# A change to a kernel

A Trainium2 kernel in raw Bass. Each change is traced through the code before it is run; then its result is given, and at the end why.

## The inputs

From the reference program:

~~~python
kernel_name = 'mk_vit_tower_cls_d1_tok_img768_r4_33856c'
~~~

The reference program's inputs, by name, type and shape:

~~~text
x: float32 [64, 224, 224, 3]
cls_tok: float32 [1, 1, 192]
L0_tok_W: float32 [3840, 192]
L0_tok_b: float32 [192]
L0_attn_ww1: float32 [2304, 192]
L0_attn_ww2: float32 [192, 768]
L0_attn_bb2: float32 [192]
L0_attn_sx1: float32 []
L0_attn_zx1: float32 []
L0_attn_sw1: float32 []
L0_attn_zw1: float32 []
L0_attn_sq: float32 []
L0_attn_zq: float32 []
L0_attn_sk: float32 []
L0_attn_zk: float32 []
L0_attn_sa: float32 []
L0_attn_za: float32 []
L0_attn_sv: float32 []
L0_attn_zv: float32 []
L0_attn_sx2: float32 []
L0_attn_zx2: float32 []
L0_attn_sw2: float32 []
L0_attn_zw2: float32 []
L0_ffn_w_in: float32 [1024, 192]
L0_ffn_g_in: float32 [192]
L0_ffn_w_out: float32 [192, 512]
L0_ffn_g_out: float32 [512]
~~~

## The kernel

This version passes the check below. Parts that the changes do not touch are left out, as marked.

~~~python
import concourse.bass as bass
from concourse import mybir
from contextlib import ExitStack
def vit_tower_kernel(nc, xt, w_tok, tok_b, cls_tok, w1t, w2t, bb2, quant, w_in_t, g_in, w_out_t, g_out,
                     h_res, x_int, z_row, out):
    fp32, bf16, i16, i32 = mybir.dt.float32, mybir.dt.bfloat16, mybir.dt.int16, mybir.dt.int32
    ALU = mybir.AluOpType
    ACT = mybir.ActivationFunctionType
    AX = mybir.AxisListType
    B, N, D = out.shape
    HEADS, DH = 12, 64
    INNER = HEADS * DH
    KH = D // 2
    TOK = [(0, 128), (128, N - 128)]
    R1 = N - 128
    GRID = 14
    KC = 6
    HB = B // 2
    HID = g_out.shape[0]
    PACK = 6
# ... lines 21 to 23 left out
    with ctx:
        def sb(name, shape, dt):
            return ctx.enter_context(nc.sbuf_tensor(name, shape, dt))
        def sem(name):
            return ctx.enter_context(nc.semaphore(name))
        def wait(eng, s, value):
            if isinstance(value, int) and value <= 0:
                return
            eng.wait_ge(s, value)
        def wait_apart(eng, s, value):
            wait(eng, s, value)
            if not isinstance(value, int):
                eng.sem_inc(s_apart[eng.engine], 1)
        psum = ctx.enter_context(nc.psum_tensor("psum", [128, 8, 512], fp32))
# ... lines 38 to 54 left out
        NR, NF, ND = KC * 5 * D, 4 * KC * D, 4 * D
        NX, NH = PACK * KC * 128, 2 * PACK * D
# ... lines 57 to 60 left out
        big = sb("big", [128, o_st + 3 * INNER], fp32)
        wraw = big[:, 0:NR].rearrange("p (a b c) -> p a b c", a=KC, b=5)
        weff = big[:, NR:NR + NF].rearrange("p (a b c) -> p a b c", a=4, b=KC)
        wmix = big[:, NR + NF:NR + NF + ND].rearrange("p (a b c) -> p a b c", a=2, b=2)
        xring = big[:, o_x:o_h].rearrange("p (a b) -> p a b", a=PACK)
        hb, hp = [big[:, o_h + k * NH:o_h + (k + 1) * NH].rearrange("p (a b c) -> p a b c", a=2, b=PACK)
# ... lines 67 to 71 left out
        rs = sb("rs", [128, 2, PACK], fp32)
        xi = big[:, o_xi:o_xb].bitcast(i16).rearrange("p (a b) -> p a b", a=PACK)
        xb = big[:, o_xb:o_st].bitcast(bf16).rearrange("p (a b c) -> p a b c", a=2, b=PACK)
# ... lines 75 to 77 left out
        w2b = sb("w2b", [128, KC, D], bf16)
        winb = sb("winb", [KH, 2, 2 * HID], bf16)
        woutb = sb("woutb", [128, 4, D], bf16)
        wsum = sb("wsum", [128, 2], fp32)
        wdeq = sb("wdeq", [128, 2], fp32)
        wsc = sb("wsc", [128, 2], fp32)
        NT16 = (N + 15) // 16 * 16
        xT = sb("xT", [128, 2, 2, 2, NT16], bf16)
        qki = sb("qki", [128, 6, 2, N], i16)
        qkb = sb("qkb", [128, 2, 12, 2, N + 1], bf16)
        vi = sb("vi", [128, 2, 2, INNER], i16)
        vb = sb("vb", [128, 3, 2, INNER], bf16)
        HN, NZ = HEADS * N, 224
        ex = big[:, 0:6 * HN].rearrange("p (i t h n) -> p i t h n", i=3, t=2, h=HEADS)
        zb = big[:, 6 * HN:8 * HN].rearrange("p (i h n) -> p i h n", i=2, h=HEADS)
        o_pt, n_pt = 8 * HN, 2 * HEADS * (N + 1)
# ... lines 94 to 98 left out
        pi = sb("pi", [128, 2, HEADS, N + 1], i16)
        oi = sb("oi", [128, 2, 6, N], i16)
        ob = sb("ob", [128, 6, N + 1], bf16)
        att = sb("att", [128, 2, 2, D], fp32)
# ... lines 103 to 109 stand in the diff
        s_weff0 = sem("weff_step")
        s_weffe = sem("weff_edge_step")
        s_stage_in = sem("stage_loaded")
        s_stage_free = sem("stage_used")
        s_wsum = sem("wsum_ready")
        s_wmean = sem("wmean_summed")
        s_x = [sem(f"x_loaded_{s}") for s in range(PACK)]
        s_emb = sem("embedding_summed")
        s_h = sem("h_ready")
        s_st = sem("stats_ready")
        s_mv = sem("mean_var_ready")
        s_ve = sem("var_eps_ready")
        s_rstd = sem("rstd_ready")
        s_rs = sem("rstd_over_s_ready")
# ... lines 124 to 130 stand in the diff
        evac = {k: sem(f"{k}_read") for k in ("qk", "v", "o", "y")}
        s_qkb = sem("qk_quantised")
        s_vb = sem("v_quantised")
        s_scores = sem("scores_summed")
# ... lines 135 to 146 left out
        s_t = {k: sem("ffn_" + k) for k in (
            "stats", "mean_var", "zc", "amax", "vareps", "x_rms", "step", "factors", "dequant", "xi",
# ... lines 149 to 153 left out
        s_wq = sem("weights_quantised")
        s_wdeq4 = sem("weight_scales_laid_out")
        s_wz = sem("w1_lower_rows_zeroed")
        s_wsc = sem("ternary_scale_step")
        s_t3o = [sem(f"ffn_stored_{p}") for p in range(2)]
        block = ctx.enter_context(nc.Block())
        INSIDE, TOP, BOTTOM, LEFT, RIGHT = 4, 1, 7, 3, 5
        CORNERS = [(0, 2), (6, 8)]
# ... lines 162 to 168 stand in the diff
        def weight_of(cls, chunk):
            quadrants = [(2 * chunk + half) // 3 for half in range(2)]
            hy, hxs = quadrants[0] // 2, [q % 2 for q in quadrants]
            row, col = cls // 3, cls % 3
            by_row = int((row == 0 and hy == 0) or (row == 2 and hy == 1))
            if col == 2 and chunk in MIXED:
                return wmix[:, MIXED.index(chunk), by_row, :]
            by_col = int((col == 0 and 0 in hxs) or (col == 2 and 1 in hxs))
            return weff[:, 2 * by_row + by_col, chunk, :]
        def folds():
            for c in range(KC):
                halves = [(2 * c + half) // 3 for half in range(2)]
                parts = [(0, 128)] if c not in MIXED else [(0, 64), (64, 128)]
                for (p0, p1), quadrant in zip(parts, halves):
                    hy, hx = quadrant // 2, quadrant % 2
                    by_none, by_col, by_row = [wraw[p0:p1, c, 1 + y + 2 * x, :]
                                               for y, x in ((hy, hx), (hy, 1 - hx), (1 - hy, hx))]
                    w = [weff[p0:p1, k, c, :] for k in range(4)]
                    mix = [wmix[p0:p1, MIXED.index(c), k, :] for k in range(2)] if c in MIXED else None
# ... lines 188 to 193 left out
                    yield both, wraw[p0:p1, c, 0, :], by_none
                    yield w[2], both, by_col
                    yield col, both, by_row
                    for dst, src in same:
                        yield dst, src, None
        FOLDS = len(list(folds()))
# ... lines 200 to 234 left out
        x_rows = x_int[0:B * N, :].rearrange("(b n) d -> b n d", b=B)
# ... lines 236 to 251 left out
        wdeq4 = sb("wdeq4", [128, 2, 2], fp32)
        MS, RMS, MAX, T_, A127, INV, S_, F_ = range(8)
        def val(which, par, k, rows, n=None):
            return pt[0:rows, (par, 1 - par)[which], k, which, 0:n]
        def pair_of(t):
            def pair(lag):
                if not isinstance(t, int):
# ... lines 259 to 271 left out
        def pair_rows(dram, j, rows, n):
            return dram[bass.ds(j * 256, rows * n), :].rearrange("(a p) d -> p a d", p=rows)
        def loads_of(j, par):
            return 16 * ((j - par) // 2 + 1) if isinstance(j, int) else 8 * (j - par) + 16
        def over_images(eng, step):
            for b in range(-2, B + 4):
                step(b, b % 2, b % 3)
        def dst_rows(dram, y, x, half, along_x):
            t0 = 1 + y * GRID + x
            img = dram[half * HB:(half + 1) * HB, :, :]
# ... lines 282 to 290 stand in the diff
            sp.dma_start(clsb[:, :], cls_tok.partition_broadcast(B)).then_inc(s_bias, 16)
            sp.wait_ge(s_stepp, 4)
            sp.dma_start(x_int[B * N:B * N + 16, :], vi[0:16, 0, 0, 0:XW].bitcast(bf16)).then_inc(s_xpad, 16)
            def load_pack(i, last=False):
                for s in range(2 if last else PACK):
# ... lines 296 to 314 stand in the diff
                if has_unit(b, -U1):
                    wait_apart(sp, s_zinv, b)
                    wait_apart(sp, s_zb, 48 * (b - 1))
                    for g in range(3):
                        sp.dma_start(z_row[g, :, :], zinv[g:128:32, 0:N]).then_inc(s_zrow, 16)
                    wait_apart(sp, s_zrow, 48 * b)
                    wait_apart(sp, s_pi, 2 * b - 4)
                    for g in range(3):
# ... lines 323 to 330 stand in the diff
            def pair_step(t, par):
                if at := pair_of(t)(0):
                    r, n = at
                    wait_apart(sp, s_t["zc"], t - 1)
                    sp.dma_start(tin[0:r, par, 0:n, :], pair_rows(h_att, t, r, n)).then_inc(s_t3[par], 16)
            over_pairs(sp, pair_step)
            for p in range(2):
# ... lines 338 to 379 stand in the diff
                kind, k, d = PIECES[n]
                if not exists(b, d):
                    return
                im, bank = b + d, bank_of(b, n)
                ip = im % 2
                act.wait_ge(full[kind], PER[kind] * im + k + 1)
                if kind == "qk":
                    if k == 0:
                        wait(act, s_qkb, b + 2)
                    act.activation(qki[:, k, :, :], psum[:, bank, 0:2 * N]
# ... lines 390 to 392 left out
                elif kind == "v":
                    t, half = k // 2, k % 2
                    r, W = TOK[t][1], INNER // 2
                    if k == 0:
                        wait(act, s_vb, im - 1)
                    act.activation(vi[0:r, ip, t, half * W:(half + 1) * W], psum[0:r, bank, 0:W], ACT.Copy,
                                   scale=factor[F_V]).then_inc(evac[kind], 1)
                elif kind == "y":
                    if im > 1:
                        wait(act, s_added[ip], added(im, ip))
                    act.activation(att[:, ip, :, :], psum[:, bank, 0:2 * D].rearrange("p (t d) -> p t d", t=2),
                                   ACT.Copy, scale=factor[F_Y]).then_inc(evac[kind], 1)
                else:
                    if k == 0:
                        wait(act, s_ob, im - 1)
                    act.activation(oi[:, ip, 2 * k:2 * k + 2, :], psum[:, bank, 0:2 * N]
# ... lines 409 to 415 left out
            def image_step(b, par, tri):
                n = 0
                for u in range(U1):
                    U = U1 * b + u
                    if exists(b, 0):
                        g, t, r = u // 2, u % 2, TOK[u % 2][1]
                        act.wait_ge(s_scores, U + 1)
                        wait(act, s_pi, 2 * b - 5 + t)
                        act.activation(ex[0:r, tri, t, 4 * g:4 * g + 4, :].rearrange("p (a h) n -> p a h n", a=2),
                                       psum[0:r, 2 * t:2 * t + 2, 0:2 * N]
                                       .rearrange("p a (h n) -> p a h n", h=2), ACT.Exp,
                                       scale=factor[F_EXP]).then_inc(s_exp, 1)
# ... lines 428 to 433 stand in the diff
                if at := pair(2):
                    r, n = at
                    act.wait_ge(s_t["xT_summed"], t - 1)
                    act.activation(zT3[:, par, 0:n, :, 0:r], psum[0:KH, 4, :].bitcast(i16)[:, 0:512]
                                   .rearrange("p (a c n) -> p a c n", a=2, c=2)[:, 0:n, :, 0:r], ACT.Copy)\
                       .then_inc(s_t["xT_read"], 1)
                if at := pair(5):
                    r, n = at
                    act.wait_ge(s_t["yT_summed"], t - 4)
                    act.activation(yT3[:, 0:n, :, 0:r], psum[:, 5, :].bitcast(i16)
                                   .rearrange("p (a c n) -> p a c n", a=2, c=4)[:, 0:n, :, 0:r], ACT.Copy)\
                       .then_inc(s_t["yT_read"], 1)
                if at := pair(3):
                    r, n = at
                    for a in range(n):
                        act.wait_ge(s_t["hid"], 2 * (t - 3) + a + 1)
                        act.wait_ge(s_t["dequant"], t - 2)
                        wait(act, s_t["y"], 2 * (t - 4) + a + 1)
                        act.activation(silu[0:r, a, :], psum[0:r, 2 * a + 1, :], ACT.Silu,
                                       scale=pt[0:r, oth, F_, 0, a:a + 1]).then_inc(s_t["silu"], 1)
                if at := pair(4):
                    r, n = at
                    act.wait_ge(s_t["factors"], t)
                    wait(act, s_t["yT_summed"], t - 5)
# ... lines 458 to 461 left out
                if at := pair(1):
                    r, n = at
                    act.wait_ge(s_t["factors"], t)
                    wait(act, s_t["xT_summed"], t - 2)
# ... lines 466 to 469 left out
                if at := pair(3):
                    r, n = at
                    for a in range(n):
                        act.wait_ge(s_t["y"], 2 * (t - 3) + a + 1)
                        if a == 0:
                            wait(act, s_t["yms"], t - 4)
                            wait(act, s_t["square"], t - 3)
# ... lines 477 to 487 left out
                if pair(4) or pair(6):
                    wait(act, s_t["o_ready"], min(t - 5, NPAIR) if isinstance(t, int) else t - 5)
# ... lines 490 to 495 left out
            for p in range(2):
                act.wait_ge(s_added[p], 32 * (B // 2))
            over_pairs(act, pair_step)
        @block.gpsimd
        def _(pool):
            nc.gpsimd.memset(ident[:, :], 0.0).then_inc(s_stepp, 1)
            nc.gpsimd.memset(ones[:, :], 1.0).then_inc(s_stepp, 1)
            nc.gpsimd.memset(neg_half[:, :], -0.5).then_inc(s_stepp, 1)
            nc.gpsimd.memset(vi[:, :, :, :], 0.0).then_inc(s_stepp, 1)
# ... lines 505 to 514 stand in the diff
                pool.wait_ge(s_weffe, count + 1)
            pool.wait_ge(s_bias, 80)
            pool.wait_ge(s_step, CONST_STEPS)
            def pack_factors(i, par, k, s0, s1, r):
                wait_apart(pool, s_mv, k + 1)
                nc.gpsimd.tensor_scalar(ve[0:r, s0:s1], mv[0:r, par, s0:s1, 1], LN_EPS, None, ALU.add)\
                    .then_inc(s_ve, 1)
                wait_apart(pool, s_ve, k + 1)
                nc.gpsimd.tensor_tensor(rstd[0:r, s0:s1], ve[0:r, s0:s1], neg_half[0:r, s0:s1], ALU.pow)\
                    .then_inc(s_rstd, 1)
                wait_apart(pool, s_rstd, k + 1)
# ... lines 526 to 532 stand in the diff
            for i in range(2):
                pack_factors(i, i, i, 0, PACK, 128)
            with pool.Fori(0, LAST // 2 - 1) as i:
                for par in range(2):
                    pack_factors(2 * i + 2 + par, par, 2 * i + 2 + par, 0, PACK, 128)
# ... lines 538 to 543 stand in the diff
                        pool.dma_start(h_res[bass.ds(b - 4, 1), t0:t0 + r, :].rearrange("a n d -> (a n) d"),
                                       att[0:r, par, t, :], accum_op=ALU.add).then_inc(s_added[par], 16)
            over_images(pool, image_step)
            def pair_step(t, par):
                pair, oth, g = pair_of(t), 1 - par, nc.gpsimd
                if at := pair(4):
# ... lines 550 to 552 left out
                    g.tensor_scalar(val(1, par, MS, r, n), val(1, par, T_, r, n), 1.0 / HID, RMS_EPS,
                                    ALU.mult, ALU.add).then_inc(s_t["yms"], 1)
# ... lines 555 to 557 left out
                if at := pair(0):
# ... lines 559 to 561 left out
                    g.tensor_scalar(val(0, par, MS, r, n), mv3[0:r, par, 0:n, 1], 1.0 + RMS_EPS,
                                    LN_EPS * RMS_EPS, ALU.mult, ALU.add).then_inc(s_t["vareps"], 1)
# ... lines 564 to 566 left out
                if at := pair(3):
                    r, n = at
                    for a in range(n):
                        pool.wait_ge(s_t["y"], 2 * (t - 3) + a + 1)
                        if a == 0:
                            wait(pool, s_t["yi"], t - 4)
                        g.tensor_tensor(yg[0:r, oth, a, :], yy[0:r, a, :], goutb[0:r, :], ALU.mult)\
                            .then_inc(s_t["yg"], 1)
            over_pairs(pool, pair_step)
# ... lines 576 to 586 stand in the diff
                ins.then_inc(s_step, 1)
                n[0] += 1
                dve.wait_ge(s_step, n[0])
            const(v.reciprocal(inv[:, :], sc[:, :]))
            const(v.tensor_copy(zi[:, :], sc[:, :]))
            const(v.tensor_copy(zr[:, :], zi[:, :]))
            const(v.tensor_scalar(lo[:, :], zr[:, :], -1.0, None, ALU.mult))
            const(v.tensor_scalar(hi[:, :], zr[:, :], -1.0, 15.0, ALU.mult, ALU.add))
            def col(t, k):
                return t[:, k:k + 1]
            const(v.tensor_tensor(col(prod, 0), col(sc, SX1), col(sc, SW1), ALU.mult))
            const(v.tensor_tensor(col(fac, F_Q), col(prod, 0), col(inv, SQ), ALU.mult))
            const(v.tensor_tensor(col(fac, F_K), col(prod, 0), col(inv, SK), ALU.mult))
            const(v.tensor_tensor(col(fac, F_V), col(prod, 0), col(inv, SV), ALU.mult))
            const(v.tensor_tensor(col(prod, 1), col(sc, SQ), col(sc, SK), ALU.mult))
            const(v.tensor_scalar(col(fac, F_EXP), col(prod, 1), float(DH) ** -0.5, None, ALU.mult))
            const(v.tensor_tensor(col(prod, 2), col(sc, SA), col(sc, SV), ALU.mult))
            const(v.tensor_tensor(col(fac, F_O), col(prod, 2), col(inv, SX2), ALU.mult))
            const(v.tensor_tensor(col(fac, F_Y), col(sc, SX2), col(sc, SW2), ALU.mult))
# ... lines 606 to 609 left out
            const(v.memset(qkb[:, :, :, :, N:N + 1], 0.0))
            const(v.memset(ob[:, :, N:N + 1], 0.0))
# ... lines 612 to 616 left out
            def clip(dst, src, s, r, which):
                return v.tensor_scalar(dst, src, lo[0:r, which:which + 1], hi[0:r, which:which + 1],
                                       ALU.max, ALU.min)
            def slot_stats(k, s, par, r, tile=None):
                if tile is None:
                    v.tensor_copy(hb[0:r, par, s, :], clsb[0:r, :]).then_inc(s_h, 1)
                else:
                    dve.wait_ge(s_emb, tile + 1)
                    v.tensor_tensor(hb[0:r, par, s, :], psum[0:r, s, 0:D], tokb[0:r, :], ALU.add).then_inc(s_h, 1)
                dve.wait_ge(s_h, k + 1)
                v.bn_stats(st[0:r, s, :], hb[0:r, par, s, :]).then_inc(s_st, 1)
            def quantise(i, par, k, s0, s1, r):
                dve.wait_ge(s_rs, k + 1)
                for s in range(s0, s1):
                    ins = v.tensor_scalar(xi[0:r, s, :], hb[0:r, par, s, :], mv[0:r, par, s, 0:1],
                                          rs[0:r, par, s:s + 1], ALU.subtract, ALU.mult)
# ... lines 633 to 639 stand in the diff
                if not isinstance(i, int) or i > 1:
                    dve.wait_ge(s_hp, i - 1)
                for s in range(PACK):
                    slot_stats(PACK * i + s, s, par, 128, PACK * i + s)
                wait_apart(dve, s_st, PACK * (i + 1))
                for s in range(PACK):
                    ins = v.bn_aggr(mv[:, par, s, :], st[:, s, :])
                ins.then_inc(s_mv, 1)
                if not isinstance(i, int) or i > 0:
                    quantise(i - 1, 1 - par, i - 1, 0, PACK, 128)
# ... lines 650 to 654 left out
            def quantise_weight(n, rows, cols, dst, scale, low, high):
                v.tensor_scalar(stage_i[0:rows, 0:cols], stage[0:rows, 0:cols], scale, None, ALU.mult)\
                    .then_inc(s_stage_free, 1)
                dve.wait_ge(s_stage_free, n + 1)
                v.tensor_scalar(dst, stage_i[0:rows, 0:cols], low, high, ALU.max, ALU.min).then_inc(s_wq, 1)
# ... lines 660 to 673 stand in the diff
                    dve.wait_ge(s_stage_in, 16 * ((0, 1, 2, 4).index(n_w) + 1))
                if n_w == 0:
                    quantise_weight(0, 128, 6 * INNER, w1b[:, :, :].rearrange("p c n -> p (c n)"),
                                    inv[:, SW1:SW1 + 1], lo[:, ZW1:ZW1 + 1], hi[:, ZW1:ZW1 + 1])
                    dve.wait_ge(s_wq, 1)
                    v.memset(w1b[64:128, 1, :], 0.0).then_inc(s_wz, 1)
                elif n_w == 1:
                    quantise_weight(1, 128, KC * D, w2b[:, :, :].rearrange("p c n -> p (c n)"),
                                    inv[:, SW2:SW2 + 1], lo[:, ZW2:ZW2 + 1], hi[:, ZW2:ZW2 + 1])
# ... lines 683 to 699 stand in the diff
            for s in range(2):
# ... lines 701 to 708 stand in the diff
                    r = TOK[t][1]
                    dve.wait_ge(s_pi, 2 * image + t + 1)
                    wait(dve, full["o"], 3 * (image - 1))
                    clip(pT[0:r, ip, t, :, 0:N], pi[0:r, t, :, 0:N], None, r, ZA).then_inc(s_pb, 1)
                def normalise(image, ip, it, t):
                    r = TOK[t][1]
                    dve.wait_ge(s_zb, 48 * (image + 1))
                    dve.wait_ge(s_exp, U1 * (image + 1))
                    wait(dve, s_pb, 2 * image + t - 1)
                    v.tensor_tensor(pi[0:r, t, :, 0:N], ex[0:r, it, t, :, :], zb[0:r, ip, :, :],
                                    ALU.mult).then_inc(s_pi, 1)
                def clip_qk(half):
                    e = pair_base(b)
                    dve.wait_ge(evac["qk"], 6 * (b + 3))
                    wait(dve, s_scores, U1 * (e - 2))
                    clip(qkb[:, e // 2 % 2, 6 * half:6 * half + 6, :, 0:N].rearrange("p c i n -> p (c i) n"),
                         qki[:, :, :, :].rearrange("p c i n -> p (c i) n"), None,
                         128, (ZQ, ZK)[half]).then_inc(s_qkb, 1)
                if has_unit(b, -3 * U1):
                    clip_probs(b - 3, nxt, 1)
                if has_unit(b, -U1):
                    dve.wait_ge(evac["v"], 4 * b)
                    wait(dve, full["o"], 3 * (b - 3))
                    clip(vb[:, (tri + 2) % 3, :, :], vi[:, nxt, :, :], None, 128, ZV).then_inc(s_vb, 1)
                    dve.wait_ge(s_zsum, b)
                    wait(dve, s_zti, b - 1)
                    v.transpose(zt[:, :, :].rearrange("p a b -> p (a b)"), psum[:, 4, 0:NZ]).then_inc(s_zt, 1)
                    dve.wait_ge(s_zt, b)
                    wait(dve, s_zinv, b - 1)
                    v.reciprocal(zti[:, :, 0:3], zt[:, :, 0:3]).then_inc(s_zti, 1)
                    dve.wait_ge(s_zti, b)
                    wait(dve, s_zrow, 48 * (b - 1))
                    v.transpose(zinv[:, :], zti[:, :, :].rearrange("p a b -> p (a b)")).then_inc(s_zinv, 1)
                if has_unit(b, -4 * U1):
                    dve.wait_ge(evac["o"], 3 * b - 9)
                    wait(dve, full["y"], b - 4)
                    clip(ob[:, :, 0:N], oi[:, par, :, :], None, 128, ZX2).then_inc(s_ob, 1)
# ... lines 746 to 753 left out
            for k in range(2):
                v.tensor_copy(wdeq4[:, k, :], wdeq[:, k:k + 1].to_broadcast([128, 2])).then_inc(s_wdeq4, 1)
            dve.wait_ge(s_wdeq4, 2)
            def pair_step(t, par):
                pair, oth = pair_of(t), 1 - par
                V = lambda k: pt[:, oth, k, :, :]
                step = s_t["step"]
                def factors(phase):
# ... lines 762 to 764 left out
                    if phase == 0:
# ... lines 766 to 771 left out
                        v.tensor_tensor(V(T_), V(RMS), V(MAX), ALU.mult).then_inc(step, 1)
                    elif phase == 1:
                        dve.wait_ge(step, 3 * t - 2)
                        v.tensor_scalar(V(A127), V(T_), Q_EPS, 1.0 / 127.0, ALU.max, ALU.mult).then_inc(step, 1)
                    elif phase == 2:
                        dve.wait_ge(step, 3 * t - 1)
                        v.reciprocal(V(INV), V(A127)).then_inc(step, 1)
                    elif phase == 3:
# ... lines 780 to 786 stand in the diff
                        if a == 0:
                            dve.wait_ge(s_t["mean_var"], t + 1)
                            wait(dve, s_t["xi"], t - 1)
                        ins = v.scalar_tensor_tensor(zc[0:r, par, a, :], tin[0:r, par, a, :],
                                                     mv3[0:r, par, a, 0:1], ginb[0:r, :],
                                                     ALU.subtract, ALU.mult)
# ... lines 793 to 800 left out
                if at := pair(4):
                    rr, nn = at
                    dve.wait_ge(s_t["yg"], 2 * (t - 4) + nn)
                    v.tensor_reduce(val(1, par, MAX, rr, nn), yg[0:rr, par, 0:nn, :], AX.X, ALU.max,
# ... lines 805 to 822 left out
                if at := pair(3):
                    rr, nn = at
                    for a in range(nn):
                        dve.wait_ge(s_t["silu"], 2 * (t - 3) + a + 1)
                        wait(dve, s_t["yg"], 2 * (t - 4) + a + 1)
                        if a == 0:
                            wait(dve, s_t["square"], t - 3)
                        v.scalar_tensor_tensor(yy[0:rr, a, :], psum[0:rr, 2 * a, :], pt[0:rr, oth, F_, 0, a:a + 1],
                                               silu[0:rr, a, :], ALU.mult, ALU.mult).then_inc(s_t["y"], 1)
# ... lines 832 to 834 left out
                if at := pair(5):
                    r, n = at
                    dve.wait_ge(s_t["o_summed"], t - 4)
                    dve.wait_ge(s_t["dequant"], t - 1)
                    dve.wait_ge(s_t3b[oth], loads_of(t - 5, oth))
                    if not isinstance(t, int) or t > 6:
                        dve.wait_ge(s_t3o[oth], loads_of(t - 7, oth))
                    for a in range(n):
                        ins = v.scalar_tensor_tensor(oo[0:r, oth, a, :], psum[0:r, 6, a * D:(a + 1) * D],
                                                     pt[0:r, par, F_, 1, a:a + 1], tres[0:r, oth, a, :],
                                                     ALU.mult, ALU.add)
# ... lines 846 to 848 left out
        def _(pe):
            mm = nc.tensor.matmul
            def tile(s, cls, p0, r):
                for c in range(KC):
                    last = mm(psum[p0:p0 + r, s, 0:D], xring[:, s, c * 128 + p0:c * 128 + p0 + r],
                              weight_of(cls, c), start=(c == 0), stop=(c == KC - 1))
                return last
            def pack(i, cls):
                for s in range(PACK):
# ... lines 858 to 865 stand in the diff
                pe.wait_ge(s_weffe, FOLDS)
                pack(P_IN + n, cls)
                if n % 2 == 1:
                    k = n // 2
                    rows = KH if k == 0 else 128
                    pe.wait_ge(s_wsum, k + 1)
                    mm(psum[:, 7, k:k + 1], ones[0:rows, :], wsum[0:rows, k:k + 1], start=True, stop=True)\
                        .then_inc(s_wmean, 1)
            for s, pair in enumerate(CORNERS):
                pe.wait_ge(s_x[s], 16 * N_PACKS)
                pe.wait_ge(s_h, PACK * (LAST - 1) + s + 1)
                for side, cls in enumerate(pair):
# ... lines 878 to 884 stand in the diff
                if kind == "qk":
                    ch = (6 * (b % 2) + k) * 128
                    return slice(0, 128), 2 * N, w1b[:, :, ch:ch + 128], xT[:, pair_base(b) // 2 % 2, :, :, 0:N]
                (t0, r), W, im = TOK[k // 2], INNER // 2, b + 1
                c0 = 2 * INNER + k % 2 * W
                return slice(0, r), W, xT[:, im // 2 % 2, :, im % 2, t0:t0 + r], w1b[:, :, c0:c0 + W]
            def projections(b, u):
# ... lines 892 to 895 left out
                for im in (pair_base(b), pair_base(b) + 1) if kind == "qk" else (b + 1,):
                    pe.wait_ge(s_xT[im % 4], 16 * (im // 4 + 1))
                for i, (bank, rows, n, left, right) in enumerate(pair):
                    if prior := before(b, FIRST[u] + i):
                        wait(pe, evac[prior[0]], prior[1])
                    for c in range(2):
                        last = mm(psum[rows, bank, 0:n], left[:, c], right[:, c], start=(c == 0), stop=(c == 1))
                    last.then_inc(full[kind], 1)
            def out_projection(b, n):
# ... lines 905 to 908 left out
                if prior := before(b, n):
                    wait(pe, evac[prior[0]], prior[1])
                pe.wait_ge(s_ob, im + 1)
                for t, (t0, r) in enumerate(TOK):
                    for c in range(6):
                        last = mm(psum[0:r, bank, t * D:(t + 1) * D], ob[:, c, t0:t0 + r], w2b[:, c, :],
                                  start=(c == 0), stop=(c == 5))
                last.then_inc(full[kind], 1)
            def weighted_values(b, tri, n):
# ... lines 918 to 921 left out
                if prior := before(b, n):
                    wait(pe, evac[prior[0]], prior[1])
                pe.wait_ge(s_pb, 2 * im + 2)
                pe.wait_ge(s_vb, im + 1)
                for c in range(2):
                    for t, r in ((0, 128), (1, R1)):
                        for i in range(2):
                            head, j = 4 * k + 2 * c + i, 4 * k + ORD.index(2 * c + i)
                            last = mm(psum[i * DH:(i + 1) * DH, bank, c * N:(c + 1) * N],
                                      vb[0:r, (tri + d) % 3, t, head * DH:(head + 1) * DH],
                                      pT[0:r, im % 2, t, j, 0:N], start=(t == 0), stop=(t == 1))
                last.then_inc(full[kind], 1)
            def scores(b, par, u):
                if exists(b, 1 if u == 5 else 0):
# ... lines 936 to 940 left out
                    wait(pe, s_exp, U1 * b + u)
                    for i in range(4):
                        head, po = 4 * (w // 2) + i, (i % 2) * DH
                        c = head // 2
                        last = mm(psum[0:r, 2 * (w % 2) + i % 2, (i // 2) * N:(i // 2 + 1) * N],
                                  qk[po:po + DH, 6 + c, t0:t0 + r], qk[po:po + DH, c, 0:N],
                                  start=True, stop=True)
                    last.then_inc(s_scores, 1)
            def sums(b, tri, u):
                for w in ((u - 2) % U1, (u - 1) % U1) if has_unit(b, u - 1) else ():
                    image, it, t, r = ((b, tri) if u else (b - 1, (tri + 2) % 3)) + (w % 2, TOK[w % 2][1])
                    pe.wait_ge(s_exp, U1 * image + w + 1)
                    if w == 0:
                        wait(pe, s_zt, image)
                    for j in range(4):
                        last = mm(psum[32 * j:32 * j + 32, 4, 0:N], sa_hot[0:r, w // 2, :],
                                  ex[0:r, it, t, 4 * (w // 2) + j, :], start=(w == 0), stop=(w == 5))
                    if w == 5:
                        last.then_inc(s_zsum, 1)
# ... lines 960 to 971 left out
            pe.wait_ge(evac["y"], B)
            def pair_step(t, par):
                pair, oth = pair_of(t), 1 - par
                if at := pair(3):
                    r, n = at
                    pe.wait_ge(s_t["xT_read"], t - 2)
                    for a in range(n):
                        wait(pe, s_t["y"], 2 * (t - 4) + a + 1)
                        for half in (1, 0):
                            for c in range(2):
                                last = mm(psum[0:r, 2 * a + half, :], zT3[:, oth, a, c, 0:r],
                                          winb[:, c, half * HID:(half + 1) * HID],
                                          start=(c == 0), stop=(c == 1))
                        last.then_inc(s_t["hid"], 1)
                if at := pair(2):
                    r, n = at
                    pe.wait_ge(s_t["xi"], t - 1)
                    wait(pe, s_t["xT_read"], t - 2)
                    dst = psum[0:KH, 4, :].bitcast(bf16)[:, 0:512].rearrange("p (a c n) -> p a c n", a=2, c=2)
                    for a in range(n):
                        for c in range(2):
                            last = nc.tensor.transpose(dst[:, a, c, 0:r], zi3[0:r, par, a, c * KH:(c + 1) * KH].bitcast(bf16),
                                                       ident[0:r, 0:r])
                    last.then_inc(s_t["xT_summed"], 1)
                if at := pair(5):
                    r, n = at
                    pe.wait_ge(s_t["yi"], t - 4)
                    wait(pe, s_t["yT_read"], t - 5)
                    dst = psum[:, 5, :].bitcast(bf16).rearrange("p (a c n) -> p a c n", a=2, c=4)
                    for a in range(n):
                        for c in range(4):
                            last = nc.tensor.transpose(dst[:, a, c, 0:r], yi3[0:r, oth, a, c * 128:(c + 1) * 128].bitcast(bf16),
                                                       ident[0:r, 0:r])
                    last.then_inc(s_t["yT_summed"], 1)
                if at := pair(5):
                    r, n = at
                    pe.wait_ge(s_t["yT_read"], t - 4)
                    wait(pe, s_t["o_ready"], t - 5)
                    for a in range(n):
                        for c in range(4):
# ... lines 1012 to 1017 stand in the diff
    import concourse.bacc as bacc
    from concourse.bass_utils import run_bass_kernel_spmd
    x = np.asarray(inputs["x"])
    B, IMG, _, C = x.shape
    P, G = 16, 14
    D = inputs["L0_tok_W"].shape[1]
    v = x.reshape(B, G, 2, P // 2, G, 2, P // 2, C).transpose(0, 1, 4, 2, 5, 3, 6, 7).reshape(B, G, G, 768)
    h = B // 2
    def along_x(y):
# ... lines 1027 to 1029 left out
    tiles = [along_x(y) for y in range(1, 13)] + [along_x(0), along_x(13), along_y(0), along_y(13)]
    tiles += [np.stack([v[:, y, 0], v[:, y, 13]]).reshape(1, 128, 768) for y in (0, 13)]
    xt = np.concatenate(tiles).reshape(98, 128, 6, 128).transpose(0, 3, 2, 1).reshape(98, 128, 768)
    w = np.asarray(inputs["L0_tok_W"]).reshape(2, P // 2, 2, P // 2, 5, C, D).transpose(0, 2, 1, 3, 5, 4, 6)
    w = w.reshape(6, 128, 5, D).transpose(1, 0, 2, 3)
# ... lines 1035 to 1040 left out
    arrays = {
        "xt": xt, "w_tok": w, "tok_b": inputs["L0_tok_b"], "cls_tok": np.asarray(inputs["cls_tok"]).reshape(D),
# ... lines 1043 to 1052 left out
    N = G * G + 1
    h_res = nc.dram_tensor("h_res", (B, N, D), mybir.dt.float32, kind="Internal").ap()
    x_int = nc.dram_tensor("x_int", (B * N + 16, 256), mybir.dt.bfloat16, kind="Internal").ap()
# ... lines 1056 to 1060 left out
~~~

## The check

Each version is built for the chip and then run in the instruction-level simulator with its race detector on. The run must end, and the outputs must be finite and agree with the reference within bounds. A version can fail by a data race, a semaphore race, a deadlock, NaN or inf, wrong values, a read of memory that it has not written, or a refusal by the build. The simulator fills memory that was never written with NaN and refuses most reads of bytes that still belong to an earlier tile.

## Change 1, to the kernel above

~~~diff
--- before.py
+++ after.py
@@ -103,7 +103,7 @@
         s_quant = sem("quant_loaded")
         s_apart = {e: sem(f"waited_{n}") for n, e in enumerate(
             (nc.sync.engine, nc.vector.engine, nc.gpsimd.engine))}
-        s_wraw = sem("wraw_loaded")
+        s_wraw = [sem(f"wraw_loaded_{c}") for c in range(KC)]
         s_bias = sem("biases_loaded")
         s_step = sem("dve_constant_step")
         s_stepp = sem("pool_constant_step")
@@ -124,7 +124,8 @@
         s_xi = sem("x_int16_ready")
         s_xb = sem("x_quantised")
         s_hp = sem("h_plus_bias_ready")
-        s_st1 = [sem(f"stage1_stored_{p}") for p in range(2)]
+        s_h1 = [sem(f"h_stored_{p}") for p in range(2)]
+        s_x1 = [sem(f"x_stored_{p}") for p in range(2)]
         s_xpad = sem("x_rows_padded")
         s_xT = [sem(f"xT_loaded_{p}") for p in range(4)]
         full = {k: sem(f"{k}_summed") for k in ("qk", "v", "o", "y")}
@@ -162,7 +163,7 @@
         P_IN = GRID - 2
         N_PACKS = P_IN + 5
         LAST = P_IN + 4
-        STORED = [PACK * LAST * 16 + 16 * 10, PACK * LAST * 16]
+        STORED = [PACK * LAST * 8 + 16 * 5, PACK * LAST * 8]
         CONST_STEPS = 24
         PEEL = P_IN - 2
         MIXED = (1, 4)
@@ -282,9 +283,23 @@
             if along_x:
                 return img[:, bass.ds(t0, 4), :]
             return img[:, t0:t0 + 3 * GRID + 1:GRID, :]
+        LATE = LAST - 3
+        def tile_rows(dram, i, s):
+            g, half = s // 2, s % 2
+            if not isinstance(i, int) or i < P_IN:
+                return dst_rows(dram, i + 1, 1 + 4 * g, half, True)
+            y, x, along_x = [(0, 1, True), (GRID - 1, 1, True), (1, 0, False), (1, GRID - 1, False)][i - P_IN]
+            return dst_rows(dram, y, x + 4 * g, half, True) if along_x else dst_rows(dram, y + 4 * g, x, half, False)
+        def corner_rows(dram):
+            for c, (y, x) in enumerate([(0, 0), (0, GRID - 1), (GRID - 1, 0), (GRID - 1, GRID - 1)]):
+                p0 = (c % 2) * B
+                yield (p0, p0 + B, c // 2), dram[:, 1 + y * GRID + x, :]
+            yield (0, B, 2), dram[:, 0, :]
         @block.sync
         def _(sp):
-            sp.dma_start(wraw[:, :, :, :], w_tok).then_inc(s_wraw, 16)
+            for c in range(KC):
+                sp.dma_start(wraw[:, c, :, :], w_tok[:, c, :, :]).then_inc(s_wraw[c], 16)
+                sp.dma_start(xring[:, c, :], xt[c:c + 1, :, :].rearrange("a p n -> p (a n)")).then_inc(s_x[c], 16)
             sp.dma_start(sc[:, :], quant.partition_broadcast(128)).then_inc(s_quant, 16)
             for dst, src in ((tokb, tok_b), (bb2b, bb2), (ginb, g_in), (goutb, g_out)):
                 sp.dma_start(dst[:, :], src.partition_broadcast(128)).then_inc(s_bias, 16)
@@ -296,19 +311,38 @@
                     wait_apart(sp, s_emb, PACK * i + s - PACK + 1)
                     sp.dma_start(xring[:, s, :], xt[bass.ds(PACK * i + s, 1), :, :]
                                  .rearrange("a p n -> p (a n)")).then_inc(s_x[s], 16)
-            load_pack(0)
             with sp.Fori(1, P_IN) as i:
                 load_pack(i)
             for i in range(P_IN, LAST):
                 load_pack(i)
             load_pack(LAST, last=True)
+            def store_h(i):
+                sp.wait_ge(s_hp, i + 1)
+                for s in range(PACK):
+                    sp.dma_start(tile_rows(h_res, i, s), hp[:, i % 2, s, :]).then_inc(s_h1[i % 2], 16)
+            for i in range(LATE, LAST - 1):
+                store_h(i)
+            sp.wait_ge(s_xb, LAST)
+            for s in range(PACK // 2, PACK):
+                sp.dma_start(tile_rows(x_rows, LAST - 1, s), xb[:, 1, s, :]).then_inc(s_x1[1], 16)
+            sp.wait_ge(s_xb, LAST + 2)
+            for rows, dst in list(corner_rows(x_rows))[0:2]:
+                sp.dma_start(dst, xb[rows[0]:rows[1], 0, rows[2], :]).then_inc(s_x1[0], 16)
             for p in range(2):
-                sp.wait_ge(s_st1[p], STORED[p])
+                sp.wait_ge(s_x1[p], STORED[p])
             sp.wait_ge(s_xpad, 16)
             def load_xT(image):
                 sp.dma_start_transpose(xT[:, image // 2 % 2, :, image % 2, :], x_int[image * N:image * N + NT16, :])\
                   .then_inc(s_xT[image % 4], 16)
             def image_step(b, par, tri):
+                if b == 0:
+                    store_h(LAST - 1)
+                    sp.wait_ge(s_hp, LAST + 2)
+                    for rows, dst in corner_rows(h_res):
+                        sp.dma_start(dst, hp[rows[0]:rows[1], 0, rows[2], :]).then_inc(s_h1[0], 16)
+                if b == 1:
+                    for p in range(2):
+                        sp.wait_ge(s_h1[p], STORED[p])
                 if exists(b, 4):
                     wait_apart(sp, full["v"], 4 * (b + 1))
                     load_xT(b + 4)
@@ -323,8 +357,7 @@
                         sp.dma_start(zb[:, 1 - par, 4 * g:4 * g + 4, :].rearrange("p h n -> p (h n)"),
                                      z_row[g, :, :].rearrange("h n -> (h n)").partition_broadcast(128))\
                           .then_inc(s_zb, 16)
-            for image in range(2):
-                load_xT(image)
+            load_xT(0)
             over_images(sp, image_step)
             for p in range(2):
                 sp.wait_ge(s_added[p], 32 * (B // 2))
@@ -338,42 +371,34 @@
                 sp.wait_ge(s_t3o[p], loads_of(NPAIR - 1 - (NPAIR - 1 - p) % 2, p))
         @block.scalar
         def _(act):
-            def store(par, y, x, half, s, along_x):
-                for src, dram in ((hp, h_res), (xb, x_rows)):
-                    act.dma_start(dst_rows(dram, y, x, half, along_x),
-                                  src[:, par, s, :]).then_inc(s_st1[par], 16)
-            def store_pack(i, par, y, x, along_x):
+            def store_pack(i, par, with_h, tiles=PACK):
                 act.wait_ge(s_xb, i + 1)
-                act.wait_ge(s_hp, i + 1)
-                for s in range(PACK):
-                    g, half = s // 2, s % 2
-                    if along_x:
-                        store(par, y, x + 4 * g, half, s, True)
-                    else:
-                        store(par, y + 4 * g, x, half, s, False)
+                if with_h:
+                    act.wait_ge(s_hp, i + 1)
+                for s in range(tiles):
+                    act.dma_start(tile_rows(x_rows, i, s), xb[:, par, s, :]).then_inc(s_x1[par], 16)
+                    if with_h:
+                        act.dma_start(tile_rows(h_res, i, s), hp[:, par, s, :]).then_inc(s_h1[par], 16)
             def load_weight(n):
                 w = (w1t, w2t, w_in_t, w_out_t)[n]
                 wait(act, s_stage_free, n)
                 act.dma_start(stage[0:w.shape[0], 0:w.shape[1]], w).then_inc(s_stage_in, 16)
             act.wait_ge(s_weffe, FOLDS)
-            act.wait_ge(s_weff0, 4)
+            act.wait_ge(s_weff0, KC)
             load_weight(0)
             with act.Fori(0, PEEL // 2) as i:
                 for par in range(2):
-                    store_pack(2 * i + par, par, 2 * i + par + 1, 1, True)
+                    store_pack(2 * i + par, par, True)
             for i in range(PEEL, LAST):
                 if (i - PEEL) in (0, 1, 3):
                     load_weight((0, 1, 3).index(i - PEEL) + 1)
-                border = [(0, 1, True), (GRID - 1, 1, True), (1, 0, False), (1, GRID - 1, False)]
-                store_pack(i, i % 2, *((i + 1, 1, True) if i < P_IN else border[i - P_IN]))
+                store_pack(i, i % 2, i < LATE, PACK if i < LAST - 1 else PACK // 2)
             act.wait_ge(s_xb, LAST + 2)
-            act.wait_ge(s_hp, LAST + 2)
-            corners = [(0, 0), (0, GRID - 1), (GRID - 1, 0), (GRID - 1, GRID - 1)]
-            for src, dram in ((xb, x_rows), (hp, h_res)):
-                for c, (y, x) in enumerate(corners):
-                    p0 = (c % 2) * B
-                    act.dma_start(dram[:, 1 + y * GRID + x, :], src[p0:p0 + B, 0, c // 2, :]).then_inc(s_st1[0], 16)
-                act.dma_start(dram[:, 0, :], src[0:B, 0, 2, :]).then_inc(s_st1[0], 16)
+            for rows, dst in list(corner_rows(x_rows))[2:]:
+                act.dma_start(dst, xb[rows[0]:rows[1], 0, rows[2], :]).then_inc(s_x1[0], 16)
+            for p in range(2):
+                act.wait_ge(s_x1[p], STORED[p])
+            act.dma_start_transpose(xT[:, 0, :, 1, :], x_int[N:N + NT16, :]).then_inc(s_xT[1], 16)
             def added(image, par):
                 return 32 * ((image - par) // 2) if isinstance(image, int) else 16 * (image - par)
             def read_piece(b, par, n):
@@ -428,6 +453,7 @@
                     for _ in SLOTS[u]:
                         read_piece(b, par, n)
                         n += 1
+            act.wait_ge(s_stage_free, 4)
             over_images(act, image_step)
             def pair_step(t, par):
                 pair, oth = pair_of(t), 1 - par
@@ -505,10 +531,11 @@
             pool.wait_ge(s_stepp, 4)
             nc.gpsimd.affine_select(out=ident[:, :], in_=ident[:, :], compare_op=ALU.not_equal, fill=1.0,
                                     base=0, pattern=[[-1, 128]], channel_multiplier=1).then_inc(s_stepp, 1)
-            pool.wait_ge(s_wraw, 16)
+            for c in range(KC):
+                pool.wait_ge(s_wraw[c], 16)
             for count, (dst, one, two) in enumerate(folds()):
                 if two is None:
-                    pool.wait_ge(s_weff0, 4)
+                    pool.wait_ge(s_weff0, KC)
                     nc.gpsimd.tensor_copy(dst, one).then_inc(s_weffe, 1)
                 else:
                     nc.gpsimd.tensor_tensor(dst, one, two, ALU.add).then_inc(s_weffe, 1)
@@ -526,7 +553,7 @@
                 nc.gpsimd.tensor_scalar(rs[0:r, par, s0:s1], rstd[0:r, s0:s1], inv[0:r, SX1:SX1 + 1], None,
                                         ALU.mult).then_inc(s_rs, 1)
                 if not isinstance(i, int) or i > 1:
-                    wait_apart(pool, s_st1[par], 16 * PACK * (i - par))
+                    wait_apart(pool, s_h1[par], 8 * PACK * (i - par))
                 nc.gpsimd.tensor_tensor(hp[0:r, par, s0:s1, :], hb[0:r, par, s0:s1, :],
                                         bb2b[0:r, :].unsqueeze(1).to_broadcast([r, s1 - s0, D]), ALU.add)\
                     .then_inc(s_hp, 1)
@@ -538,6 +565,9 @@
             pack_factors(LAST, 0, LAST, 2, 3, B)
             pack_factors(LAST, 0, LAST + 1, 0, 2, 128)
             def image_step(b, par, tri):
+                if b == 4:
+                    for p in range(2):
+                        pool.wait_ge(s_h1[p], STORED[p])
                 if has_unit(b, -4 * U1):
                     wait_apart(pool, evac["y"], b - 3)
                     for t, (t0, r) in enumerate(TOK):
@@ -576,11 +606,10 @@
         @block.vector
         def _(dve):
             v = nc.vector
-            dve.wait_ge(s_wraw, 16)
-            for k in range(1, 5):
-                v.tensor_tensor(weff[:, 0, :, :], wraw[:, :, 0, :] if k == 1 else weff[:, 0, :, :],
-                                wraw[:, :, k, :], ALU.add).then_inc(s_weff0, 1)
-                dve.wait_ge(s_weff0, k)
+            for c in range(KC):
+                dve.wait_ge(s_wraw[c], 16)
+                v.tensor_reduce(weff[:, 0, c, :], wraw[:, c, :, :].rearrange("p k d -> p d k"), AX.X, ALU.add)\
+                    .then_inc(s_weff0, 1)
             dve.wait_ge(s_quant, 16)
             n = [0]
             def const(ins):
@@ -633,7 +662,7 @@
                 ins.then_inc(s_xi, 1)
                 dve.wait_ge(s_xi, k + 1)
                 if not isinstance(i, int) or i > 1:
-                    wait(dve, s_st1[par], 16 * PACK * (i - par))
+                    wait(dve, s_x1[par], 8 * PACK * (i - par))
                 clip(xb[0:r, par, s0:s1, 0:D], xi[0:r, s0:s1, :], None, r, ZX1)
                 clip(xb[0:r, par, s0:s1, D:XW], xi[0:r, s0:s1, 128:D], None, r, ZX1).then_inc(s_xb, 1)
             def pack_step(i, par):
@@ -660,14 +689,13 @@
             def ternary_sum(k, rows, cols):
                 v.tensor_reduce(wsum[0:rows, k:k + 1], stage[0:rows, 0:cols], AX.X, ALU.add,
                                 apply_absolute_value=True).then_inc(s_wsum, 1)
-            def ternary_weight(n, k, rows, cols, dst):
+            def ternary_scale(k, rows, cols):
                 dve.wait_ge(s_wmean, k + 1)
                 v.tensor_scalar(wdeq[:, k:k + 1], psum[:, 7, k:k + 1], 1.0 / (rows * cols), Q_EPS,
                                 ALU.mult, ALU.max).then_inc(s_wsc, 1)
                 dve.wait_ge(s_wsc, 2 * k + 1)
                 v.reciprocal(wsc[:, k:k + 1], wdeq[:, k:k + 1]).then_inc(s_wsc, 1)
                 dve.wait_ge(s_wsc, 2 * k + 2)
-                quantise_weight(n, rows, cols, dst, wsc[0:rows, k:k + 1], -1.0, 1.0)
             for n_w, i in enumerate(range(PEEL, LAST)):
                 pack_step(i, i % 2)
                 if n_w in (0, 1, 2, 4):
@@ -683,17 +711,18 @@
                 elif n_w == 2:
                     ternary_sum(0, KH, 4 * HID)
                 elif n_w == 3:
-                    ternary_weight(2, 0, KH, 4 * HID, winb[:, :, :].rearrange("p c n -> p (c n)"))
+                    ternary_scale(0, KH, 4 * HID)
+                    quantise_weight(2, KH, 4 * HID, winb[:, :, :].rearrange("p c n -> p (c n)"),
+                                    wsc[0:KH, 0:1], -1.0, 1.0)
                 elif n_w == 4:
                     ternary_sum(1, 128, 4 * D)
                 else:
-                    ternary_weight(3, 1, 128, 4 * D, woutb[:, :, :].rearrange("p c n -> p (c n)"))
+                    ternary_scale(1, 128, 4 * D)
             K = PACK * LAST
             dve.wait_ge(s_hp, LAST - 1)
             slot_stats(K, 2, 0, B)
             dve.wait_ge(s_st, K + 1)
             v.bn_aggr(mv[0:B, 0, 2, :], st[0:B, 2, :]).then_inc(s_mv, 1)
-            quantise(LAST - 1, 1, LAST - 1, 0, PACK, 128)
             for s in range(2):
                 slot_stats(K + 1 + s, s, 0, 128, K + s)
             dve.wait_ge(s_st, K + 3)
@@ -701,8 +730,11 @@
                 ins = v.bn_aggr(mv[:, 0, s, :], st[:, s, :])
             ins.then_inc(s_mv, 1)
             v.memset(psum[:, 4, N:NZ], 1.0).then_inc(s_pad, 1)
+            quantise(LAST - 1, 1, LAST - 1, 0, PACK, 128)
             quantise(LAST, 0, LAST, 2, 3, B)
             quantise(LAST, 0, LAST + 1, 0, 2, 128)
+            quantise_weight(3, 128, 4 * D, woutb[:, :, :].rearrange("p c n -> p (c n)"), wsc[:, 1:2], -1.0, 1.0)
+            dve.wait_ge(s_wq, 4)
             def image_step(b, par, tri):
                 nxt = 1 - par
                 def clip_probs(image, ip, t):
@@ -780,7 +812,8 @@
                         dve.wait_ge(step, 3 * t)
                         v.tensor_tensor(V(S_), V(INV), V(RMS), ALU.mult).then_inc(s_t["factors"], 1)
                     else:
-                        v.tensor_tensor(V(F_), V(A127), wdeq4[:, :, :], ALU.mult).then_inc(s_t["dequant"], 1)
+                        v.scalar_tensor_tensor(V(F_), V(A127), 1.0, wdeq4[:, :, :], ALU.mult, ALU.mult)\
+                            .then_inc(s_t["dequant"], 1)
                 def centre(a):
                     if (at := pair(0)) and a < at[1]:
                         r, n = at
@@ -858,8 +891,16 @@
                     pe.wait_ge(s_x[s], 16 * (i + 1))
                     wait(pe, s_h, PACK * (i - 1) + s + 1)
                     tile(s, cls, 0, 128).then_inc(s_emb, 1)
-            pe.wait_ge(s_weff0, 4)
-            pack(0, INSIDE)
+            for d in range(PACK + KC - 1):
+                for s in range(PACK):
+                    c = d - s
+                    if 0 <= c < KC:
+                        pe.wait_ge(s_weff0, c + 1)
+                        pe.wait_ge(s_x[s], 16)
+                        last = mm(psum[:, s, 0:D], xring[:, s, c * 128:(c + 1) * 128], weight_of(INSIDE, c),
+                                  start=(c == 0), stop=(c == KC - 1))
+                        if c == KC - 1:
+                            last.then_inc(s_emb, 1)
             with pe.Fori(1, P_IN) as i:
                 pack(i, INSIDE)
             for n, cls in enumerate([TOP, BOTTOM, LEFT, RIGHT]):
@@ -878,7 +919,8 @@
                     last = tile(s, cls, side * B, B)
                 last.then_inc(s_emb, 1)
             pe.wait_ge(s_h, PACK * LAST + 3)
-            pe.wait_ge(s_wq, 4)
+            pe.wait_ge(s_wq, 2)
+            pe.wait_ge(s_wsc, 3)
             pe.wait_ge(s_pad, 1)
             pe.wait_ge(s_wz, 1)
             def part(b, kind, k):
@@ -1012,6 +1054,7 @@
                             last = mm(psum[0:r, 6, a * D:(a + 1) * D], yT3[:, a, c, 0:r], woutb[:, c, :],
                                       start=(c == 0), stop=(c == 3))
                     last.then_inc(s_t["o_summed"], 1)
+            pe.wait_ge(s_wq, 4)
             over_pairs(pe, pair_step)
 def kernel(**inputs):
     import numpy as np
~~~

### Trace

1. Inventory of the hunks, in order.
- `s_wraw` becomes six semaphores.
- `s_st1` splits into `s_h1` and `s_x1`, and `STORED` is halved.
- `tile_rows`, `corner_rows` and `LATE` appear.
- SP loads `wraw` by chunk, interleaved with the six `xring` slots of pack 0.
- SP takes over the h stores of packs 13 to 15 and the corners, half of pack 15's x, and two x corners. It waits for `s_h1` at b == 1.
- `load_xT(1)` moves to ACT.
- ACT stores less and waits `s_stage_free` 4.
- Pool waits on `s_wraw[c]`, `s_weff0` KC and `s_h1`, with the full `s_h1` wait at b == 4.
- DVE builds `weff[:, 0]` with six reduces. It splits `ternary_weight`, moves `quantise(LAST - 1)` and `quantise_weight(3)` later, and uses `scalar_tensor_tensor` for F_.
- PE runs pack 0 diagonally, waits `s_wq` 2 and `s_wsc` 3, and waits `s_wq` 4 before the pairs.

2. Prologue loads. KC = PACK = 6, so c indexes both `wraw[:, c]` and `xring[:, c]`. Pack 1's load of slot s waits `s_emb` for 6 + s - 6 + 1 = s + 1. PE's third increment therefore frees slot 2. The removed `load_pack(0)` had only waits of value at most 0 for s = 0 to 5 with i = 0 (s - 5), so no order is lost.

3. Reduce. `wraw[:, c, :, :]` is [128, 5, D], viewed as [128, D, 5], and X reduces it to [128, D] in fp32. Each of the six outputs is disjoint. Pool's copies wait for `s_weff0` KC, and ACT's first stage load waits for KC and FOLDS. Both are final counts of increments that fire on completion, DVE's for KC and Pool's for FOLDS.

4. Diagonal matmuls. Does interleaving groups clear has_written bits of another group? The Trainium skill's PSUM page limits the clear to the 2 KiB bank that is written, and slot s uses bank s alone. For INSIDE, `weight_of` gives `weff[:, 0, c, :]`, covered by `s_weff0 >= c + 1`. The final chunk of slot s falls at d = s + 5, so `s_emb` rises in slot order 0 to 5, as DVE's `tile + 1` waits expect.

5. Store counts. P_IN = 12, LAST = 16, LATE = 13.
- `s_h1[1]`: ACT stores packs 1, 3, ..., 11 (6 × 96 = 576), and SP stores 13 and 15 (192), which makes 768.
- `s_h1[0]`: ACT stores 0 to 12 (672), SP stores 14 (96) and five corners (80), which makes 848.
- `s_x1[1]`: packs 1 to 13 give 672, then three tiles by ACT and three by SP, which makes 768.
- `s_x1[0]`: 768 + 2 × 16 (SP) + 3 × 16 (ACT) = 848.
All four equal `STORED`.

6. Can SP increments meet a wait meant for ACT's? Pool at pack 13 waits 8·6·12 = 576. SP's pack 13 store needs `s_hp >= 14`, which comes after that wait. Pack 15 waits 672, pack 13 included, and pack 15's own stores need `s_hp` 16. At LAST, 768 includes pack 14, and the corners need `s_hp` 18. DVE's x waits (pack 15: 672; LAST: 768) have the same shape, since the corner stores need `s_xb` 18. Every partial total is met by exactly one set.

7. Deadlock around SP. `store_h(13)` follows `load_pack(16)`, which waits `s_emb` 92, PE's tile 91. PE needs only h of pack 14 for that. DVE's `pack_step(15)` waits `s_hp` 14, and Pool reaches 14 after ACT's pack 11 stores. Pool's hp 15 then needs SP's pack 13 store, already reachable. `s_rs` 16 is issued before that hp wait. `store_h(15)` at b == 0 needs `s_hp` 16, and no engine needed for it waits on later SP work. There is no cycle.

8. DVE reordering. Slot 2 of `hb` parity 0 is rewritten after `s_hp` 15, so Pool has read pack 14. Pack 14's `quantise` is finished. `mv` parity 1 and `rs` parity 1 stay intact for the delayed `quantise(15)`, because the corners use parity 0. `s_mv`, `s_xi` and `s_xb` still rise in k order: 16, 17, 18.

9. Aliasing in `big`. With D = 192 the known parts are NR 5760, NF 4608, ND 768, NX 4608 and NH 2304. The offsets in lines 57 to 60 are left out; laid end to end, hb is at 15744, hp 18048 to 20352, xi 20352, xb 20928 and `o_st` 22464. `ex` covers 0 to 14184, `zb` 14184 to 18912, and o_pt 18912 onward. Do late h stores still read hp when `zb` or `pT` overwrites it? SP issues `zb` first at b = 1, after both `s_h1` waits. `pT` needs `s_pi`, which `normalise` raises only after `s_zb >= 48`. Both chains pass through the completed stores, so the overlap is closed.

10. Stage buffers. Their definition is left out. The tail of `big`, 3·INNER words, equals 4608 int16 and fits `stage_i`; ACT's FOLDS wait fits `stage` over `wraw`. `ex` would overlap `stage`, and ACT waits `s_stage_free` 4 before `over_images`. The second pass reading `stage_i` lies above `ex`, and DVE waits `s_wq` 4 before writing `pT` there. That rests on the layout inferred, not seen.

11. PE's earlier start. `s_wq` 2 covers w1b and w2b, and `s_wz` the zeroed rows. Bank 7 was read by `ternary_scale(1)`, whose first op makes `s_wsc` 3. `s_pad` covers bank 4. `winb` and `woutb` are first used in pair steps, behind `s_wq` 4.

12. h_res accumulation. Images run in Python from b = -2, so b == 4 occurs. Pool waits both `STORED` totals before the first `accum_op` of image 0, so no plain store is outstanding.

13. xT image 1. `xT[:, 0, :, 1, :]` and rows `x_int[N:N + NT16]` match `load_xT(1)`; semaphore index 1 matches too. ACT waits both x totals first. Image 1's rows do not reach the pad. The next increment of `s_xT[1]` is image 5, after full v 8, which follows PE's wait of 16. However, SP's transposes of images 0, 2 and 3 are unordered with ACT's. The skill's DMA page says two transposing streams in flight can silently corrupt each other on the chip. The destinations are disjoint, so no two of their writes share bytes. Whether the simulator models this crossbar fault the Trainium skill does not say, and the check runs in the simulator.

14. F_ op. `(A127 × 1.0) × wdeq4` has equal [128, 2, 2] shapes, all taken from partition 0, and the same value. The waits around it are kept. The change adds about seven semaphores, by the names printed.

15. Weighing: counts, order and aliases close. The riskiest new access is the late hp reads under `zb` and `pT`, closed by `sp.wait_ge(s_h1[p], STORED[p])` at b == 1. The remaining doubts are the crossbar hazard, which belongs to hardware, and the unseen layout lines. The forecast is a pass.

Verdict before the run: it passes the check (chance of passing: 77 in 100).

### Result

The version failed with a data race.

~~~text
RaceCondition: Single-core race (core 0)
WRITE(big) without proper synchronization with prior op READ(big) which is DVE instruction #468, but this WRITE is only synchronized with DVE instructions through #467.
Prior Instruction I-6388 : DVE TensorScalarPtr wait:S[x_stored_1]>=672 out=[dt.bfloat16@big_set+43392:[[49536, 128], [256, 6], [1, 192]]] in=[dt.int16@big_set+40704:[[49536, 128], [1, 1152]], dt.float32@lo_set+1:[[16, 128], [1, 1]], dt.float32@hi_set+1:[[16, 128], [1, 1]]] op0=AluOpType.max reverse0=False op1=AluOpType.min reverse1=False apply_transpose=False is_tensor_scalar_addr=False is_scalar_tensor_tensor=False is_tensor_tensor_scan=False negate_second_output=False 
Current Instruction I-6391 : DVE TensorScalarPtr wait:S[rstd_over_s_ready]>=17 out=[dt.int16@big_set+41088:[[49536, 64], [1, 192]]] in=[dt.float32@big_set+16128:[[24768, 64], [1, 192]], dt.float32@mv_set+4:[[24, 64], [1, 1]], dt.float32@rs_set+2:[[12, 64], [1, 1]]] op0=AluOpType.subtract reverse0=False op1=AluOpType.mult reverse1=False apply_transpose=False is_tensor_scalar_addr=False is_scalar_tensor_tensor=False is_tensor_tensor_scan=False negate_second_output=False  update:S[x_int16_ready]++1
~~~

## Trying a fix

The message sets two DVE instructions against each other. I-6388, number 468, is the first `clip` of `quantise(LAST - 1, ...)`: it reads six slots of `xi`, 1152 int16 from 40704. I-6391 writes 192 int16 from 41088, slot 2 on 64 partitions, in `quantise(LAST, 0, LAST, 2, 3, B)`. Its latest own-engine wait, `s_xi` 16, covers only number 467. Before the change, the `s_h` waits in the corners' `slot_stats` stood between them; moving `quantise(LAST - 1, ...)` below those calls set the fault off. A repair needs a wait on completion of both pack 15 clips. The second raises `s_xb` to 16, `LAST`. One wait before the first corner quantise also covers slots 0 and 1 and keeps the new order. `quantise_weight(3, ...)` shows no such slip: its source was waited for, and `stage_i` is apart from `xi`.

~~~diff
--- before.py
+++ after.py
@@ -732,4 +732,5 @@
             v.memset(psum[:, 4, N:NZ], 1.0).then_inc(s_pad, 1)
             quantise(LAST - 1, 1, LAST - 1, 0, PACK, 128)
+            dve.wait_ge(s_xb, LAST)
             quantise(LAST, 0, LAST, 2, 3, B)
             quantise(LAST, 0, LAST + 1, 0, 2, 128)
~~~

Each `quantise` raises `s_xb` once, so 16 arrives from pack 15's second clip, after its first, and the corner increments come only after the wait. DVE waits there on its own issued work, so no new cycle arises and no count changes. The two corner calls use disjoint slots of `xi`. The remaining risk is a race hidden until now in the image phase, where `pT`, `zb` and late stores share `big` through left-out layout lines. Chance of passing: 85 in 100.

The patched version failed with a data race.

~~~text
RaceCondition: Serialization hazard (transpose DMA then transpose DMA): the earlier instruction completes at semaphore $140 >= 16 and engine Activation has only waited for $140 >= 0 when the current instruction issues; two descriptor streams (different issuing engines or SWDGE queues) may have crossbar transposes in flight at the same time. On trn2 both complete with status ok while whole source rows can land in the wrong columns of both destinations. Make that engine wait for the value the earlier instruction completes at, its full completion count: a smaller count, or waiting only until the earlier instruction has issued, is not enough.
Earlier instruction:
I-219 :  SP DmaTransposeAnt wait:S[x_rows_padded]>=16 out=[dt.bfloat16@xT_set:[[1664, 128], [416, 2], [1, 208]]] in=[dt.bfloat16@x_int_set:[[256, 208], [1, 256]]] tile_src_rows=16 tile_src_cols=128  update:S[xT_loaded_0]+=16
[cut]
~~~

### A second try, on top of the first

The first fault is gone: the new message names a hazard that it hid. `load_xT(0)` on SP, I-219, is followed by a transpose on Activation, whose wait for semaphore $140 stands at 0 where the full count is 16; the rest is cut. The only transpose printed on ACT is image 1's, moved there by the change, with waits for `s_x1` alone. Step 13 saw this hazard, but the forecast weighed it as outside the check. SP's `load_xT(b + 4)` for image 2 is likewise unordered after ACT's. A repair must keep both streams apart in both directions. Waits on `s_xT[0]` and `s_xT[1]` across two engines would do, but image 1 on SP makes one stream of all transposes, behind the same `s_x1` totals and `s_xpad`, with no new wait.

~~~diff
--- before.py
+++ after.py
@@ -358,5 +358,6 @@
                                      z_row[g, :, :].rearrange("h n -> (h n)").partition_broadcast(128))\
                           .then_inc(s_zb, 16)
-            load_xT(0)
+            for image in range(2):
+                load_xT(image)
             over_images(sp, image_step)
             for p in range(2):
@@ -399,5 +400,4 @@
             for p in range(2):
                 act.wait_ge(s_x1[p], STORED[p])
-            act.dma_start_transpose(xT[:, 0, :, 1, :], x_int[N:N + NT16, :]).then_inc(s_xT[1], 16)
             def added(image, par):
                 return 32 * ((image - par) // 2) if isinstance(image, int) else 16 * (image - par)
~~~

All printed DMA transposes now issue from SP, as in the version before the change, so no second crossbar stream exists. `s_xT[1]` still gets 16 for image 1, and PE's wait is unchanged. ACT keeps its two `s_x1` waits, whose totals are met by stores already issued by then, so no cycle arises. What remains is a race further on, most likely over reused words of `big` or the late `h_res` stores; steps 9 and 12 order those. Chance of passing: 86 in 100.

The patched version passed the check.

The run confirms the pair of patches in simulation (the patched version was not run on a chip). They cure both faults and give up image 1's transpose on ACT. By the printed lines ACT's two `s_x1` waits now guard nothing and could go; no run without them is shown. Not all the stores they count are "already issued by then": SP's may come later, but wait on no later ACT work. That `stage_i` lies apart from `xi` was a guess at left-out lines.

## Why change 1 failed

Two DVE instructions that touch the same bytes, a read and then a write, need between them a wait that shows an increment made by a DVE compute instruction at or after the read (a `sem_inc` issued after it does not count), or an explicit drain. That the later write must be synchronized with the earlier read, on one engine too, comes from the first message. Before the change, `dve.wait_ge(s_st, K + 3)` also stood between the two calls. Harm on a chip is unclear: what the Trainium skill's VectorE page measures is stale same-engine reads after writes.

The second rule is that a DMA transpose may issue only after the full completion count of every earlier DMA transpose from another issuing engine. Before the change SP issued them all.

The trace in hindsight. Step 8 went wrong. It visited this reordering and checked `hb`, `mv`, `rs` and the counts ("`s_mv`, `s_xi` and `s_xb` still rise in k order"), but never asked who last read `xi`. Increasing counts were taken as order between accesses. Step 15's "counts, order and aliases close" was therefore false for order, and so was its forecast of a pass.

Step 13 saw the ACT transpose beside SP's and cited the right warning, but left open whether the simulator covers it, and step 15 set it aside as a matter of hardware. The first try's run shows that the check refuses it. Disjoint destinations are no defence, since the hazard lies in the crossbar and not in shared bytes.

The offsets inferred in step 9 for `xi` and `o_st` agree with the first message: `xi` at 40704 int16, and a row of 24768 words.

To carry over. When a block is moved next to another that reuses the same buffer on one engine, list the last reader of that buffer and find a wait on an increment that a compute instruction of that engine makes at or after it, or an explicit drain. Waits inside the block that used to stand between may have been the only protection. When a DMA transpose is moved to another engine, order it by full completion counts against the transposes that stay behind, both before and after it.
